# A change to a kernel

A Trainium2 kernel in Tile. Each change is traced through the code before it is run; then its result is given, and at the end why.

## The inputs

From the reference program:

~~~python
kernel_name = 'mk_xattn_ffn_d2_seqx_r4_1a9d7b'
~~~

The reference program's inputs, by name, type and shape:

~~~text
x: float32 [4, 512, 512]
ctx_1024: float32 [4, 512, 256]
L0_xattn_in_proj_w: float32 [512, 256]
L0_xattn_conv_w: float32 [512, 4]
L0_xattn_conv_b: float32 [512]
L0_xattn_x_proj_w: float32 [48, 512]
L0_xattn_dt_proj_w: float32 [512, 16]
L0_xattn_dt_proj_b: float32 [512]
L0_xattn_A_log: float32 [512, 16]
L0_xattn_D: float32 [512]
L0_ffn_gate_weight: float32 [64, 512]
L0_ffn_gate_up_proj: float32 [64, 384, 512]
L0_ffn_down_proj: float32 [64, 512, 192]
L0_ffn_similarity: float32 [64, 64]
L1_xattn_Wq: float32 [512, 2048]
L1_xattn_Wk: float32 [256, 2048]
L1_xattn_Wv: float32 [256, 2048]
L1_xattn_Wo: float32 [2048, 512]
L1_xattn_gq: float32 [128]
L1_xattn_gk: float32 [128]
L1_ffn_w1: float32 [2048, 512]
L1_ffn_w2: float32 [512, 2048]
~~~

## The kernel

This version passes the check below. Parts that the changes do not touch are left out, as marked.

~~~python
from contextlib import ExitStack
import concourse.bass as bass
import concourse.tile as tile
from concourse import mybir
from concourse._compat import with_exitstack
from concourse.masks import make_identity
F32 = mybir.dt.float32
F16 = mybir.dt.float16
BF16 = mybir.dt.bfloat16
I16 = mybir.dt.int16
I32 = mybir.dt.int32
U32 = mybir.dt.uint32
# ... lines 13 to 17 left out
P = 128
B, S, DM = 4, 512, 512
NT = B * S // P
NC = DM // P
CTX = 256
EPS = 1e-5
DS, DC, DR = 16, 4, 16
NG = 4
E, TOPK, SEL, FI = 64, 8, 4, 192
THRESH = 0.5
FL = FI - P
ROOMS = ((352, 2), (328, 4), (312, 8), (300, 12), (292, 16), (284, 24), (276, 30), (268, 36),
         (264, 40), (256, 46), (248, 54), (240, 58), (232, E))
THREE = 40
LESS = [(m - less, end) for (m, end), less in zip(ROOMS, [m for m, _ in ROOMS[1:]] + [0])]
ROOM = [next(m for m, end in ROOMS if i < end) for i in range(E)]
BASE = [2 * i + min(i, THREE) for i in range(E + 1)]
ROWS = [sum(ROOM[:i]) for i in range(E + 1)]
NB = BASE[E]
# ... lines 37 to 43 stand in the diff
class Common:
    def __init__(self, tc, pool):
        nc = tc.nc
        self.tc, self.nc, self.pool = tc, nc, pool
        self.ident = pool.tile([P, P], F32, name="ident")
        make_identity(nc, self.ident)
        self.ones = pool.tile([P, P], F32, name="ones")
        nc.vector.memset(self.ones, 1.0)
        self.half = pool.tile([P, 1], F32, name="mhalf")
        nc.vector.memset(self.half, -0.5)
    def gains(self, w):
        nc, pool = self.nc, self.pool
        g = pool.tile([HD, 2], F32, name="gains")
        nc.gpsimd.dma_start(g[:, 0:1], w["gq"])
        nc.gpsimd.dma_start(g[:, 1:2], w["gk"])
        self.gkq = pool.tile([HD, 1], F32, name="gkq")
        nc.gpsimd.tensor_tensor(self.gkq, g[:, 0:1], g[:, 1:2], ALU.mult)
        nc.gpsimd.tensor_scalar(self.gkq, self.gkq, HD ** -0.5, None, ALU.mult)
def rsqrt(nc, pool, out, v, tag):
    shape = list(out.shape)
    r = pool.tile(shape, F32, name=f"rs_r_{tag}", tag=f"rs_r_{tag}")
    t = pool.tile(shape, F32, name=f"rs_t_{tag}", tag=f"rs_t_{tag}")
    nc.scalar.activation(t, v, AF.Sqrt)
    nc.vector.reciprocal(r, t)
    nc.vector.tensor_tensor(t, r, r, ALU.mult)
    nc.vector.tensor_tensor(t, t, v, ALU.mult)
    nc.vector.tensor_scalar(t, t, -0.5, 1.5, ALU.mult, ALU.add)
    nc.vector.tensor_tensor(out, r, t, ALU.mult)
def layernorm_stats(nc, pool, xs, tag):
    n = len(xs)
    mv = pool.tile([P, n, 2], F32, name=f"mv_{tag}", tag=f"mv_{tag}")
    for i, x in enumerate(xs):
# ... lines 76 to 81 left out
    rsqrt(nc, pool, rstd, ve, tag)
    return mv, rstd
class Plan:
    def __init__(self):
        self.steps, self.count, self.now = [], 0, 0
    def at(self, time, f, *a):
        self.steps.append((time, self.count, f, a))
# ... lines 89 to 95 left out
class Stats:
    def __init__(self, cm, x_all, pool, work):
        self.cm, self.x_all, self.work = cm, x_all, work
# ... lines 99 to 101 left out
    def tile(self, t):
        nc = self.cm.nc
        st = self.work.tile([P, 6], F32, name="s_st")
        nc.vector.bn_stats(st, self.x_all[:, t, :])
        nc.vector.bn_aggr(self.mv[t // NC][:, t % NC, :], st)
# ... lines 107 to 113 left out
class Gate:
    W = E + SEL
    def __init__(self, cm, x_all, w, dr, const, work, rows, turned, psum, stats):
        self.cm, self.x_all, self.dr, self.stats = cm, x_all, dr, stats
# ... lines 118 to 121 left out
        self.four = const.tile([P, TOPK], F32, name="four")
        nc.vector.memset(self.four, 2.0)
        self.s = {}
    def norm(self, t):
        nc = self.nc
        b, i = divmod(t, NC)
        xn = self.s[t] = self.rows.tile([P, DM], F32, name="g_xn")
        nc.scalar.activation(xn, self.x_all[:, t, :], AF.Identity,
                             bias=self.stats.nmr[b][:, i:i + 1],
                             scale=self.stats.rstd[b][:, i:i + 1])
        nc.sync.dma_start(self.dr["xn"][t * P:(t + 1) * P, :], xn)
    def turn(self, t):
# ... lines 134 to 176 left out
def ssm_phase(ctx, cm, x_all, w, kv, router_stats):
    tc, nc = cm.tc, cm.nc
    pool = {n: ctx.enter_context(tc.tile_pool(name=f"a_p{n}", bufs=n)) for n in (1, 2, 3, 4, 5, 6)}
    cp = ctx.enter_context(tc.tile_pool(name="a_const", bufs=1))
    small = ctx.enter_context(tc.tile_pool(name="a_small", bufs=2))
    dp = ctx.enter_context(tc.tile_pool(name="a_dram", bufs=1, space=DRAM))
    ps = ctx.enter_context(tc.tile_pool(name="a_ps", bufs=1, space=PSUM))
    py = ctx.enter_context(tc.tile_pool(name="a_py", bufs=1, space=PSUM))
    pda = ctx.enter_context(tc.tile_pool(name="a_pda", bufs=2, space=PSUM))
    KC = CTX // P
    NP = DS // 2
# ... lines 188 to 218 left out
    for at, rows_ in ((slice(0, DR), slice(0, DR)), (slice(R // 2, R), slice(DR, DR + 2 * DS))):
# ... lines 220 to 253 left out
            nc.tensor.matmul(pin, winT[:, k, c * P:(c + 1) * P], s["ctx"][:, k, DC - 1:],
                             start=k == 0, stop=k == KC - 1)
    def take_conv_0(c):
# ... lines 257 to 262 left out
        nc.scalar.activation(u, pin, AF.Identity, bias=vecs["conv_b"][:, c:c + 1],
                             scale=vecs["conv_w"][:, c, DC - 1:])
# ... lines 265 to 275 left out
    def fold(c):
        t = wsc[c] = pool[3].tile([P, DC, CTX], F32, name="wsc", tag="dBu" if c < 3 else "hc")
        for j in range(DC):
            scale = vecs["conv_w"][:, c, j:j + 1]
# ... lines 280 to 316 left out
    def silu_gz(b):
        s = st[b]
        for c in range(NC):
            gz = pool[5].tile([P, S], F32, name="gz")
            nc.scalar.activation(gz, x_all[:, b * NC + c, :], AF.Silu, bias=s["nmr"][:, c:c + 1],
                                 scale=s["rstd"][:, c:c + 1])
# ... lines 323 to 333 left out
        for name, row in (("bb", g * NG), ("cb", DS + g * NG)):
# ... lines 335 to 374 left out
    def load_wv(n):
        g = n // (S // P) % (H // HG)
        cols = slice(g * HG * HD, (g + 1) * HG * HD)
# ... lines 378 to 382 left out
        at = slice(DC - 1 + kc * P, DC - 1 + (kc + 1) * P)
        for k in range(KC):
            nc.tensor.matmul(pv, st[b]["ctx"][:, k, at], Wv[:, k, :], start=k == 0,
                             stop=k == KC - 1)
# ... lines 387 to 400 left out
    def decays(q, early=False):
        if q < len(seq) and q not in dAs:
# ... lines 403 to 405 left out
            for j in range(2):
                n = 2 * i + j
                nc.scalar.activation(dAs[q][:, j, :], st[b]["delta"][c], AF.Exp,
                                     scale=negA[:, c, n:n + 1])
# ... lines 410 to 436 left out
    def direct(b, c):
        st[b]["Du"] = pool[1].tile([P, S], F32, name="Du")
        nc.scalar.activation(st[b]["Du"], st[b]["u"][c], AF.Copy, scale=vecs["D"][:, c:c + 1])
# ... lines 440 to 450 left out
        t = pool[1].tile([P, NC, P], F32, name="yg")
# ... lines 452 to 498 left out
    keys = Keys(cm, w, kv, cm.k_small, lambda n: pool[1].tile([P, S], F32, name=f"k_{n}",
                                                              tag={"sq": "e", "kT": "wt"}[n]),
                key_bank, lambda b: (st[b]["ctx"], DC - 1))
# ... lines 502 to 578 left out
    for q, (b, c, i) in enumerate(seq):
# ... lines 580 to 585 left out
        if i == 3:
            direct(b, c)
# ... lines 588 to 595 left out
        late = 6 if c == NC - 1 or q < NP else 1
        if i == late + 1:
# ... lines 598 to 600 left out
        if i == late:
# ... lines 602 to 633 left out
def moe_phase(ctx, cm, x_all, w, kv, dr, router_stats, out):
    tc, nc = cm.tc, cm.nc
    keep = ctx.enter_context(tc.tile_pool(name="b_keep", bufs=1))
    dp = ctx.enter_context(tc.tile_pool(name="b_dram", bufs=1, space=DRAM))
    y_dram = dp.tile([ROWS[E], DM], F32, name="y_dram")
    z_dram = dp.tile([NOV * P, DM], F32, name="z_dram")
    r = dict(wk=keep.tile([P, NT, TOPK], F32, name="wk"),
             pos=keep.tile([P, NT, TOPK], I32, name="pos"),
# ... lines 642 to 646 left out
    tern = Ternary(cm, keep, w)
    late = ctx.enter_context(tc.tile_pool(name="b_late", bufs=1))
    with ExitStack() as es:
        more = es.enter_context(tc.tile_pool(name="b_more", bufs=1))
        keys = Keys(cm, w, kv, cm.k_small, None, None, None)
        with tc.manual_schedule(), tc.tile_pool(name="e_w", bufs=4) as wp:
            ex = Experts(cm, w, dr, y_dram, r, wp)
            route(cm, x_all, w, dr, router_stats, r, more, late, keys, ex)
            ctx_k = ex.run(tern, more, late, keys, kv)
        many = nc.values_load(r["many"][0:1, 0:1], min_val=0, max_val=NOV)
# ... lines 657 to 663 stand in the diff
    for t in range(NT):
        for k in range(TOPK):
            combine_slot(cm, gp, x_all, y_dram, wk, pos, t, k)
def combine_slot(cm, pool, x_all, y_dram, wk, pos, t, k):
    nc = cm.nc
    yg = gather(nc, pool, "yg", DM, y_dram[:, :], pos[:, t, k:k + 1])
    nc.vector.scalar_tensor_tensor(x_all[:, t, :], yg, wk[:, t, k:k + 1], x_all[:, t, :],
                                   ALU.mult, ALU.add)
@with_exitstack
def route(ctx, cm, x_all, w, dr, router_stats, r, more, late, keys, ex):
    tc, nc = cm.tc, cm.nc
    cp = ctx.enter_context(tc.tile_pool(name="r_const", bufs=1))
    p2 = ctx.enter_context(tc.tile_pool(name="r_p2", bufs=2))
    p3 = ctx.enter_context(tc.tile_pool(name="r_p3", bufs=3))
    ps = ctx.enter_context(tc.tile_pool(name="r_ps", bufs=1, space=PSUM))
    pt2 = ctx.enter_context(tc.tile_pool(name="r_pt", bufs=2, space=PSUM))
    pl1 = ctx.enter_context(tc.tile_pool(name="r_pl", bufs=1, space=PSUM))
    vec, gp, act, pe = nc.vector, nc.gpsimd, nc.scalar, nc.tensor
    plan = Plan()
    LOW, SL = 11, TOPK
# ... lines 684 to 687 left out
    def iota(shape, name, pattern, mult=0, dtype=I32, long=False):
        t = late.tile(shape, dtype, name=name, tag="hq") if long else cp.tile(shape, dtype, name=name)
        gp.iota(t, pattern=pattern, base=0, channel_multiplier=mult)
        return t
    def cast(t, name, dtype=F32):
        f = c[name] = cp.tile(list(t.shape), dtype, name=name)
# ... lines 694 to 704 left out
    def made(name, shape, pattern, mult=0, dtype=F32):
# ... lines 706 to 719 left out
    router = Gate(cm, x_all, w, dr, cp, p2, p3, pt2, pl1, router_stats)
    nc.sync.dma_start(sim, w["similarity"])
    k_ctx = cp.tile([P, CTX // P, S], F32, name="k_ctx")
    nc.sync.dma_start(k_ctx, w["ctxT"][:, S:2 * S].rearrange("(k p) s -> p k s", p=P))
    keys.load(H // 2, H, late, "hid")
    keys.row = lambda n: cp.tile([P, S], F32, name=f"k_{n}")
    keys.psum = lambda shape, name: pl1.tile(shape, F32, name=name, tag="k")
    keys.ctx = lambda b: (k_ctx, 0)
    heads = list(range(H // 2, H))
    def some_key():
        keys.task(1, heads.pop(0))
    m48 = r["m48"] = more.tile([P, NT, 2, E], F16, name="m48")
    mT = late.tile([E, NT, P], F16, name="mT", tag="Th")
# ... lines 733 to 735 left out
    def count(t):
# ... lines 737 to 740 left out
        h, i = divmod(t, HALF)
# ... lines 742 to 808 left out
        at = slice(h * HALF, (h + 1) * HALF)
# ... lines 810 to 816 left out
        at = slice(h * HALF, (h + 1) * HALF)
        v = p2.tile([P, HALF, TOPK], I32, name="v")
        vec.tensor_scalar(v, top[:, at, :], -1.0, None, ALU.add)
        for out, op, by in ((col, ALU.arith_shift_right, 7), (lin, ALU.bitwise_and, P - 1)):
# ... lines 821 to 834 left out
        act.activation(ot, ol, AF.Copy, scale=c["tok"][:, t:t + 1])
        c["ot", t], c["ob", t] = ot, ob
    def tokens(t):
        if t == 0:
            c["list"] = pt2.tile([P, 3 * E], F32, name="plist", tag="pt")
# ... lines 840 to 854 left out
        ks = cp.tile([E, E], F32, name="keys")
# ... lines 856 to 859 left out
        c["at"] = cp.tile([E, E], F16, name="at")
        vec.tensor_scalar(c["at"], c["e"][0:E, :], place, None, ALU.is_equal)
# ... lines 862 to 867 left out
    def to_places():
# ... lines 869 to 875 left out
        pk = ps.tile([P, 3, E], F32, name="ptok", tag="big1")
# ... lines 877 to 899 left out
    for t in range(2):
        ahead("norm", t)
        ahead("turn", t)
# ... lines 903 to 905 left out
    for t in range(0, NT, 2):
        ahead("turn", t + 2)
# ... lines 908 to 912 left out
        ahead("turn", t + 3)
# ... lines 914 to 965 left out
    plan.run()
    assert not heads
class Keys:
    KC = CTX // P
    KB = S // P
    def __init__(self, cm, w, kv, small, row, psum, ctx, direct=None):
        self.cm, self.nc, self.w, self.kv = cm, cm.nc, w, kv
        self.small, self.row, self.psum, self.ctx, self.direct = small, row, psum, ctx, direct
# ... lines 974 to 980 stand in the diff
                                   self.w["Wk"][:, cols].rearrange("(k p) e -> p k e", p=P))
        for h in range(h0, h1):
            self.wk[h] = t[:, :, (h - h0) * HD:(h - h0 + 1) * HD]
    def task(self, b, h):
        ctx, at = self.ctx(b)
        pk = self.psum([HD, S], "pk")
        for k in range(self.KC):
            self.nc.tensor.matmul(pk, self.wk[h][:, k, :], ctx[:, k, at:at + S], start=k == 0,
                                  stop=k == self.KC - 1)
        self.pk = b, h, pk
    def evict(self, vec=None):
        if self.pk is None:
            return
        b, h, pk = self.pk
        sq, kT = self.row("sq"), self.row("kT")
        self.nc.scalar.activation(sq, pk, AF.Square)
        if vec is None:
            self.nc.scalar.activation(kT, pk, AF.Copy, scale=self.cm.gkq)
        else:
            vec.tensor_scalar(kT, pk, self.cm.gkq, None, ALU.mult)
        self.nc.sync.dma_start(self.kv["k"][b, h], kT)
        self.pk, self.sq = None, (b * H + h, sq)
    def squares(self):
        if self.sq is None:
            return
        i, sq = self.sq
        pss = self.psum([P, self.KB], "kpss")
        for j in range(self.KB):
            self.nc.tensor.matmul(pss[:, j:j + 1], sq[:, j * P:(j + 1) * P], self.cm.ones[:, 0:1],
                                  start=True, stop=True)
        self.sq, self.pss = None, (i, pss)
    def take(self):
        if self.pss is None:
            return
        i, pss = self.pss
# ... lines 1016 to 1022 stand in the diff
        self.pss = None
def gather(nc, pool, name, width, table, index):
    n = index.shape[0]
    t = pool.tile([P, width], F32, name=name)
    nc.gpsimd.indirect_dma_start(out=t[0:n, :], out_offset=None, in_=table,
                                 in_offset=bass.IndirectOffsetOnAxis(ap=index, axis=0))
    return t
class Expert:
    def __init__(self, cm, wp, sp, yp, ps, pg, po, w, xn_dram):
        self.cm, self.nc = cm, cm.nc
        self.wp, self.sp, self.yp, self.ps, self.pg, self.po = wp, sp, yp, ps, pg, po
        self.w, self.xn_dram = w, xn_dram
    def load(self, widx, toks):
        s = {}
        self.load_rows(s, toks)
        self.load_weights(s, widx)
        return s
    def load_rows(self, s, toks):
        s["n"] = [t.shape[0] for t in toks]
        s["xg"] = [gather(self.nc, self.wp, f"xg{min(j, 1)}", DM, self.xn_dram[:, :], t)
                   for j, t in enumerate(toks)]
# ... lines 1044 to 1049 left out
    def turn_x(self, s, j):
# ... lines 1051 to 1082 left out
    def down(self, s, outs):
        nc, n, h, wd, W = self.nc, s["n"], s["h"], s["wd"], DM // 2
        rows = [slice(j * P, j * P + m) for j, m in enumerate(n)]
        halves = slice(0, FL), slice(FL, P)
        narrow = len(n) == 3 and n[2] <= P // 2
        wide = n[:2] if narrow else n
        pos = [self.po.tile([P, DM], F32, name="po") for _ in n]
        for j, m in enumerate(wide):
            nc.tensor.matmul(pos[j][0:m, :], h[:, 0, rows[j]], wd[:, 0, :], start=True, stop=False)
        if narrow:
            parts = [(pos[2][i * FL:i * FL + n[2], 0:W], slice(i * W, (i + 1) * W))
                     for i in range(2)]
            for out, at in parts:
                nc.tensor.matmul(out, h[:, 0, rows[2]], wd[:, 0, at], start=True, stop=False)
            for (out, at), half in zip(parts, halves):
                nc.tensor.matmul(out, h[half, 1, rows[2]], wd[half, 1, at], start=False, stop=True)
        for j, m in enumerate(wide):
            half = halves[j % 2]
            nc.tensor.matmul(pos[j][0:m, :], h[half, 1, rows[j]], wd[half, 1, :], start=False,
                             stop=True)
        for j, (m, out) in enumerate(zip(n, outs)):
            yo = self.yp.tile([P, DM], F32, name="yo")
            if narrow and j == 2:
                for (po, at), half, copy in zip(parts, halves,
# ... lines 1107 to 1110 left out
            else:
                (nc.scalar.copy if j == 1 else nc.vector.tensor_copy)(yo[0:m, :], pos[j][0:m, :])
                nc.sync.dma_start(out, yo[0:m, :])
class Experts:
    def __init__(self, cm, w, dr, y_dram, r, wp):
        self.cm, self.w, self.dr, self.y_dram, self.r, self.wp = cm, w, dr, y_dram, r, wp
# ... lines 1117 to 1126 left out
    def run(self, tern, more, late, keys, kv):
        with ExitStack() as es:
            return self.run_in(es, tern, more, late, keys, kv)
    def run_in(self, ctx, tern, more, late, keys, kv):
        cm, ex, st = self.cm, self.ex, self.st
        tc = cm.tc
        ex.sp = ctx.enter_context(tc.tile_pool(name="e_s", bufs=2))
        ex.yp = ctx.enter_context(tc.tile_pool(name="e_y", bufs=3))
        ex.ps = ctx.enter_context(tc.tile_pool(name="e_ps", bufs=2, space=PSUM))
        ex.pg = ctx.enter_context(tc.tile_pool(name="e_pg", bufs=3, space=PSUM))
        ex.po = ctx.enter_context(tc.tile_pool(name="e_po", bufs=3, space=PSUM))
        tp = ctx.enter_context(tc.tile_pool(name="e_t", bufs=2))
        kp = ctx.enter_context(tc.tile_pool(name="e_k", bufs=1))
        key_list, ctx_k = key_tasks(keys, self.w, kp, late, ex.ps)
        slots, norms = slot_tasks(cm, self.dr, kv, self.r, more, ex.ps)
        tasks = slots + tern.tasks(tp, ex.ps) + norms
# ... lines 1143 to 1147 left out
        for i in range(E + 2):
# ... lines 1149 to 1151 left out
            for m in range(3):
                if 1 <= i <= E:
                    ex.gate_up(st[i - 1], m)
                if i < E:
                    ex.turn_x(st[i], m)
            if i >= 2 and key_list:
                key_list.pop(0)()
            if i >= 2:
                ends = list(range(ROWS[i - 2], ROWS[i - 1], P)) + [ROWS[i - 1]]
                ex.down(st[i - 2], [self.y_dram[r0:r1, :] for r0, r1 in zip(ends, ends[1:])])
                while tasks and done < (i - 1) * many / QUOTA:
                    tasks.pop(0)()
                    done += 1
            keys.squares()
        assert not tasks and not key_list
# ... lines 1167 to 1195 stand in the diff
    vec, gp, act, pe = nc.vector, nc.gpsimd, nc.scalar, nc.tensor
    c = {}
    codes, chosen = r["codes"], r["chosen"]
    wt = r["weights"] = pool.tile([P, NT, E], F32, name="wt")
    tmp = pool.tile([P, NT, E], F32, name="slot_tmp")
    LOW = 11
    top = pool.tile([P, NT, TOPK], F32, name="slot_top")
    def rooms():
        place, room, nov = r["place"], r["room"], r["nov"]
        t = pool.tile([E, 1], F32, name="s_t")
        for n, (less, end) in enumerate(LESS):
            out = room if n == 0 else t
            vec.tensor_scalar(out, place, float(end), float(less), ALU.is_lt, ALU.mult)
# ... lines 1209 to 1214 left out
        first = c["first"] = pool.tile([E, 1], F32, name="s_first")
        for n, (less, end) in enumerate(LESS):
            out = first if n == 0 else t
            vec.tensor_scalar(out, place, float(end), float(less), ALU.min, ALU.mult)
            if n > 0:
                vec.tensor_tensor(first, first, t, ALU.add)
# ... lines 1221 to 1226 left out
        vec.tensor_tensor(first, first, e, ALU.subtract)
# ... lines 1228 to 1231 left out
    def row(name):
        d = pool.tile([E, E], F32, name="s_diag")
        vec.tensor_scalar(d, cm.ident[0:E, 0:E], c[name], None, ALU.mult)
        pp = ps.tile([P, E], F32, name="prow", tag="pt")
        pe.matmul(pp, cm.ones[0:E, :], d, start=True, stop=True)
        c[name] = pool.tile([P, E], F32, name=f"s_{name}_row")
        vec.tensor_copy(c[name], pp)
    def load():
        nc.sync.dma_start(wt, dr["z"][:, :, 0, 0:E].rearrange("t p e -> p t e"))
# ... lines 1241 to 1249 left out
    def remap(q):
        at = slice(q * NC, (q + 1) * NC)
# ... lines 1252 to 1260 left out
    def inside(n):
# ... lines 1262 to 1265 left out
        elif n == 2:
            vec.tensor_tensor(codes, codes, bmid(c["first"], NT), ALU.add)
# ... lines 1268 to 1279 left out
            vec.tensor_reduce(r["wk"][:, :, k:k + 1], tmp, AX.X, ALU.add)
# ... lines 1281 to 1283 left out
        vec.tensor_tensor(r["wk"], r["wk"], f, ALU.mult)
        vec.tensor_scalar(f, top, -1.0, 0.0, ALU.add, ALU.max)
        vec.tensor_copy(r["pos"], f)
    KB = S // P
    late = {b * H + h for b, h in KEYS_LATE}
    cols = []
# ... lines 1290 to 1295 left out
    def key_norms(step):
        if step == 0:
            c["rk"] = pool.tile([P, n], F32, name="krk")
# ... lines 1299 to 1324 left out
def rest(ctx, cm, x_all, w, xn_dram, z_dram, r, many):
    tc, nc = cm.tc, cm.nc
    vec, gp = nc.vector, nc.gpsimd
    cp = ctx.enter_context(tc.tile_pool(name="o_const", bufs=1))
    p2 = ctx.enter_context(tc.tile_pool(name="o_p2", bufs=2))
    shape = [P, NT, TOPK]
    def iota(shape, name, pattern, mult=0, dtype=F32):
# ... lines 1332 to 1344 left out
    with tc.tile_pool(name="o_ps", bufs=1, space=PSUM) as ps:
# ... lines 1346 to 1373 left out
        ef, inner, over, wo, row = (cp.tile(shape, F32, name=f"o_{n}")
# ... lines 1375 to 1396 left out
        pos = cp.tile(shape, I32, name="o_pos")
# ... lines 1398 to 1400 left out
        parts = []
        for name, op, by in (("blk", ALU.arith_shift_right, 7), ("lin", ALU.bitwise_and, P - 1)):
# ... lines 1403 to 1408 left out
        for t in range(NT):
            for k in range(TOPK):
                ob = p2.tile([P, NOV], F16, name="o_ob")
                vec.tensor_scalar(ob, iota_b16, parts[0][:, t, k:k + 1], None, ALU.is_equal)
                ol = p2.tile([P, P], F16, name="o_ol")
                vec.tensor_scalar(ol, iota_p16, parts[1][:, t, k:k + 1], tokf[:, t:t + 1],
                                  ALU.is_equal, ALU.mult)
                nc.tensor.matmul(ptok, ol, ob, start=t == 0 and k == 0,
                                 stop=t == NT - 1 and k == TOPK - 1)
# ... lines 1418 to 1431 left out
    ps = ctx.enter_context(tc.tile_pool(name="o_eps", bufs=1, space=PSUM))
    pg = ctx.enter_context(tc.tile_pool(name="o_pg", bufs=3, space=PSUM))
    ex = Expert(cm, wp, wp, wp, ps, pg, ps, w, xn_dram)
    with tc.For_i(0, many, 1) as i:
        at = wp.tile([P, 2], I32, name="o_at")
        vec.tensor_copy(at[:, 0:1], tok[:, bass.ds(i, 1)])
        vec.tensor_copy(at[:, 1:2], widx[:, bass.ds(i, 1)])
        s = ex.load(at[:, 1:2], [at[:, 0:1]])
        ex.turn_x(s, 0)
# ... lines 1441 to 1443 left out
    combine(cm, x_all, z_dram, wo, pos)
class Ternary:
    def __init__(self, cm, keep, w):
        self.cm, self.w = cm, w
# ... lines 1448 to 1452 left out
    def tasks(self, pool, ps):
        cm, nc = self.cm, self.cm.nc
        L = NC * DH // (2 * NC)
        def load(n, c):
            t = pool.tile([P, L], F32, name="wf")
            if n == 0:
                nc.sync.dma_start(t, self.w["w1T"][c // 2 * P:(c // 2 + 1) * P,
                                                   c % 2 * L:(c % 2 + 1) * L])
            else:
                k = L // DM
                src = self.w["w2T"].rearrange("(k p) o -> p k o", p=P)
                nc.sync.dma_start(t.rearrange("p (k o) -> p k o", k=k),
                                  src[:, c * k:(c + 1) * k, :])
            return t
        loads = [(n, c) for n in range(2) for _ in range(2) for c in range(2 * NC)]
        ready = []
        def fetch():
            if loads:
                ready.append(load(*loads.pop(0)))
        def add(n, c):
            nc.vector.tensor_reduce(self.part[n][:, c:c + 1], ready.pop(0), AX.X, ALU.add,
                                    apply_absolute_value=True)
            fetch()
# ... lines 1476 to 1482 left out
        def round_(n, c):
# ... lines 1484 to 1486 left out
            nc.scalar.activation(self.out[n][:, c * L:(c + 1) * L], t, AF.Copy, bias=-MAGIC)
            fetch()
        nc.vector.tensor_copy(self.identb, cm.ident)
        calls = [(fetch,), (fetch,)]
        for n in range(2):
            calls += [(add, n, c) for c in range(2 * NC)] + [(mean, n)]
            calls += [(round_, n, c) for c in range(2 * NC)]
        return [lambda f=f, a=a: f(*a) for f, *a in calls]
def quantize(nc, out, t, scale):
# ... lines 1496 to 1502 stand in the diff
    pmm = ctx.enter_context(tc.tile_pool(name="c_pmm", bufs=3, space=PSUM))
    psc = ctx.enter_context(tc.tile_pool(name="c_psc", bufs=2, space=PSUM))
    ptr = ctx.enter_context(tc.tile_pool(name="c_ptr", bufs=2, space=PSUM))
    pav = ctx.enter_context(tc.tile_pool(name="c_pav", bufs=1, space=PSUM))
    W4 = HG * HD
    KB = S // P
    NG4 = H // HG
    half = pool[1].tile([P, HG], F32, name="half")
    nc.vector.memset(half, -0.5)
    groups = [(b, g) for b in range(B) for g in range(NG4)]
    heads = [(b, g, h) for b, g in groups for h in range(HG)]
    xnTs, st = {}, {}
    ks, vs, eTs, oTs, es = {}, {}, {}, {}, {}
    rows = [(t, k) for t in range(NT) for k in range(TOPK)]
    ygs = []
    def fetch(n, into=None):
        for _ in range(n):
            t, k = rows.pop(0)
            yg = pool[4].tile([P, DM], F32, name="yg") if into is None else into
            nc.gpsimd.indirect_dma_start(
                out=yg, out_offset=None, in_=y_dram[:, :],
                in_offset=bass.IndirectOffsetOnAxis(ap=pos[:, t, k:k + 1], axis=0))
            ygs.append((yg, t, k))
    def add(n):
        for _ in range(n):
            yg, t, k = ygs.pop(0)
            nc.vector.scalar_tensor_tensor(x_all[:, t, :], yg, wk[:, t, k:k + 1], x_all[:, t, :],
                                           ALU.mult, ALU.add)
    def stats(t, name):
        sts = small.tile([P, 6], F32, name=f"st_{name}")
        nc.vector.bn_stats(sts, x_all[:, t, :])
        mv = small.tile([P, 2], F32, name=f"mv_{name}")
        nc.vector.bn_aggr(mv, sts)
        ve = small.tile([P, 1], F32, name=f"ve_{name}")
        nc.gpsimd.tensor_scalar(ve, mv[:, 1:2], EPS, None, ALU.add)
        rstd = small.tile([P, 1], F32, name=f"rstd_{name}")
        nc.gpsimd.tensor_tensor(rstd, ve, half[:, 0:1], ALU.pow)
        st[name, t] = mv, rstd
    def normed(t, name):
        mv, rstd = st.pop((name, t))
        xn = st[name, t] = pool[1].tile([P, DM], F32, name=f"xn_{name}")
        nc.vector.tensor_scalar(xn, x_all[:, t, :], mv[:, 0:1], rstd, ALU.subtract, ALU.mult)
        return xn
    def turn_x(t):
# ... lines 1547 to 1552 left out
    def load_q(j):
# ... lines 1554 to 1559 left out
    def load_o(b, g):
        s = st[b, g]
        s["Wo"] = pool[2].tile([P, HG, DM], F32, name="Wo")
        nc.sync.dma_start(s["Wo"], w["Wo"][g * W4:(g + 1) * W4, :].rearrange("(h p) e -> p h e",
                                                                             p=P))
    def load_kv(n):
        if n < len(heads):
            b, g, h = heads[n]
            kT = pool[3].tile([HD, S], F32, name="kT")
            nc.sync.dma_start(kT, kv["k"][b, g * HG + h])
            rk = pool[2].tile([HD, S], F32, name="rk")
            first = (b * H + g * HG + h) * KB
            r = kv["r"][first:first + KB, :].rearrange("n p -> (n p)")
            nc.sync.dma_start(rk, r.unsqueeze(0).to_broadcast([HD, S]))
# ... lines 1574 to 1583 stand in the diff
        pq = pmm.tile([P, HG, HD], F32, name="pq", tag="pmm")
        for c in range(NC):
            nc.tensor.matmul(pq.rearrange("p h d -> p (h d)"), xnTs[b * NC + i][:, c, :],
                             s["Wq"][:, c, :], start=c == 0, stop=c == NC - 1)
        sq = pool[1].tile([P, HG, HD], F32, name="sq")
        nc.scalar.activation(sq, pq, AF.Square)
        s["q"] = pq, sq
    def norm_q(b, g):
        pq, sq = st[b, g]["q"]
        ms = small.tile([P, HG], F32, name="qms")
        nc.vector.tensor_reduce(ms, sq, AX.X, ALU.add)
        rq = small.tile([P, HG], F32, name="rq")
        nc.gpsimd.tensor_scalar(ms, ms, 1.0 / HD, EPS, ALU.mult, ALU.add)
        nc.gpsimd.tensor_tensor(rq, ms, half, ALU.pow)
        st[b, g]["q"] = pq, rq
    def scale_q(b, g):
        pq, rq = st[b, g]["q"]
        qn = st[b, g]["q"] = pool[1].tile([P, HG, HD], F32, name="qn")
        nc.vector.tensor_tensor(qn, pq, rq.unsqueeze(2).to_broadcast([P, HG, HD]), ALU.mult)
    def turn_q(b, g, i):
        s = st[b, g]
        if i == 0:
            s["qT"] = pool[2].tile([HD, HG, S], F32, name="qT")
        qn = s.pop("q")
        pt = ptr.tile([P, HG, P], F32, name="pqt", tag="pt")
        for h in range(HG):
            nc.tensor.transpose(pt[:, h, :], qn[:, h, :], cm.ident)
        nc.scalar.copy(s["qT"][:, :, i * P:(i + 1) * P], pt)
    def scores(n, i):
        b, g, h = heads[n]
        pscore = psc.tile([P, S], F32, name="psc")
        nc.tensor.matmul(pscore, st[b, g]["qT"][:, h, i * P:(i + 1) * P], ks[n],
                         start=True, stop=True)
        mx = small.tile([P, 1], F32, name="mx")
        nc.vector.tensor_reduce(mx, pscore, AX.X, ALU.max, negate=True)
        e = pool[3].tile([P, S], F32, name="e")
        tot = small.tile([P, 1], F32, name="tot")
        nc.scalar.activation(e, pscore, AF.Exp, bias=mx, accum_out=tot)
        es[n, i] = e, tot
    def weights(n, i):
# ... lines 1624 to 1626 left out
    def turn(n, i):
        if i == 0:
            eTs[n] = pool[1].tile([P, KB, S], F32, name="eT")
        e, _ = es.pop((n, i))
        pt = ptr.tile([P, KB, P], F32, name="pet", tag="pt")
        for kc in range(KB):
            nc.tensor.transpose(pt[:, kc, :], e[:, kc * P:(kc + 1) * P], cm.ident)
        nc.scalar.copy(eTs[n][:, :, i * P:(i + 1) * P], pt)
    def values(n):
        po = pav.tile([HD, S], F32, name="po")
        eT, v = eTs.pop(n), vs.pop(n)
        for kc in range(KB):
            nc.tensor.matmul(po, v[:, kc, :], eT[:, kc, :], start=kc == 0, stop=kc == KB - 1)
        oTs[n] = pool[7].tile([HD, S], F32, name="oT")
        nc.scalar.copy(oTs[n], po)
    def project(j, i, pool=pmm, tag="pmm"):
        b, g = groups[j]
        px = pool.tile([P, DM], F32, name="px", tag=tag)
        for h in range(HG):
            nc.tensor.matmul(px, oTs[j * HG + h][:, i * P:(i + 1) * P], st[b, g]["Wo"][:, h, :],
                             start=h == 0, stop=h == HG - 1)
        st["px", i] = px
    def take_projected(j, i):
        xv = x_all[:, groups[j][0] * NC + i, :]
# ... lines 1651 to 1653 left out
    w1 = tern.out[0].rearrange("p (c o) -> p c o", c=NC)
    w2 = tern.out[1].rearrange("p (k o) -> p k o", k=NH)
    ff = {}
    def scales(mx, wm, name):
        nc.vector.tensor_scalar(mx, mx, EPS, None, ALU.max)
        sc = small.tile([P, 1], F32, name=f"sc{name}")
        nc.vector.reciprocal(sc, mx)
        nc.vector.tensor_scalar(sc, sc, 127.0, None, ALU.mult)
        de = small.tile([P, 1], F32, name=f"de{name}")
# ... lines 1663 to 1674 left out
    def ffn_xq(t):
        sc, de = ff.pop(t)
        xq = pool[1].tile([P, DM], BF16, name="xq")
        quantize(nc, xq, st.pop(("d", t)), sc)
        ff[t] = de, xq
    def ffn_xT(t):
        de, xq = ff.pop(t)
        xT = pool[1].tile([P, NC, P], BF16, name="Tx")
        turn_b(xT, xq, NC, "x")
        ff[t] = de, xT
    def ffn_up(t, half):
        if half == 0:
            de, xT = ff.pop(t)
            turn = t >= NT - NC and t % 2
            hid = (pool[1] if turn else late).tile([P, DH], F32, name="hid",
# ... lines 1690 to 1693 left out
        hid = ff[t][0]
# ... lines 1695 to 1700 left out
    def ffn_max(t, n):
        hid, hmx = ff[t]
        nc.vector.tensor_reduce(hmx[:, n:n + 1], hid[:, n * CH:(n + 1) * CH], AX.X, ALU.max,
                                apply_absolute_value=True)
    def ffn_h(t):
        hid, hmx = ff.pop(t)
        mx = small.tile([P, 1], F32, name="mxb")
        nc.vector.tensor_reduce(mx, hmx, AX.X, ALU.max)
        turn = t >= NT - NC and t % 2
        hq = (pool[2] if turn else late).tile([P, DH], BF16, name="hq", tag="qT" if turn else "hq")
        ff[t] = hid, hq, *scales(mx, tern.mean[1], "b")
    def ffn_hq(t, n):
        hid, hq, sc, de = ff[t]
        at = slice(n * CH, (n + 1) * CH)
        quantize(nc, hq[:, at], hid[:, at], sc)
    def ffn_hT(t, n):
        hid, hq, sc, de = ff[t]
        if n == 0:
            ff["hT"] = late.tile([P, NH, P], BF16, name="Th")
        turn_b(ff["hT"][:, n * 8:(n + 1) * 8, :], hq[:, n * 8 * P:(n + 1) * 8 * P], 8, "h")
# ... lines 1721 to 1726 left out
    def ffn_y(t):
        *_, de = ff.pop(t)
        po = ff.pop(("po", t))
        y = ff[t] = pool[1].tile([P, DM], F32, name="y", tag="sq" if t >= NT - NC else "xn_d")
        nc.vector.scalar_tensor_tensor(y, po, de, x_all[:, t, :], ALU.mult, ALU.add)
    def store(t):
        nc.sync.dma_start(out[t * P:(t + 1) * P, :], ff.pop(t))
    front, back = {}, {}
    def put(where, u, f, *a):
        where.setdefault(u, []).append((f, *a))
    last = len(groups) - 1
    for n, (b, g, h) in enumerate(heads):
        j = n // HG
        u = n * KB
        if j < last and j > 0:
            after = groups[j + 1]
            put(front, u + 1, queries, *after, h)
            put(back, u + 2, norm_q, *after)
            put(back, u + 3, scale_q, *after)
            put(front, u + 4, turn_q, *after, h)
        if j > 0:
            put(front, u + 4, project, j - 1, h)
            put(back, u + 5, take_projected, j - 1, h)
        if h == 0:
            put(back, u, load_q, j + 2)
            put(back, u + 1, load_o, b, g)
        put(back, u + 3, load_kv, n + 3)
        put(back, u + 3, norm_k, n + 2)
        at = n % H
        if b + 1 < B:
            for k in range(3):
                if 0 <= 3 * (at - 2) + k < NC * TOPK:
                    put(back, u + k, add, 1)
            if 0 <= 3 * (at - 1) < NC * TOPK:
                put(back, u + 2, fetch, min(3, NC * TOPK - 3 * (at - 1)))
            if at >= 11 and at < 15:
                t = (b + 1) * NC + at - 11
                put(back, u + 1, stats, t, "c")
                put(back, u + 3, normed, t, "c")
                put(front, u + 4, turn_x, t)
        if b > 0 and h == 1:
            t = (b - 1) * NC + g
            put(back, u + 2, stats, t, "d")
            put(back, u + 4, ffn_x, t)
            put(back, u + 5, ffn_xq, t)
            put(front, u + 6, ffn_xT, t)
            put(front, u + 7, ffn_up, t, 0)
            put(front, u + 11, ffn_up, t, 1)
            for k, at in enumerate((8, 9, 12, 12)):
                put(back, u + at, ffn_max, t, k)
            put(back, u + 12, ffn_h, t)
            for k in range(4):
                put(back, u + 13 + k // 2, ffn_hq, t, k)
            put(front, u + 14, ffn_hT, t, 0)
            put(front, u + 15, ffn_hT, t, 1)
            put(front, u + 15, ffn_down, t, 0)
            put(front, u + 19, ffn_down, t, 1)
            put(back, u + 20, ffn_y, t)
            put(back, u + 21, store, t)
    def do(where, u):
        for f, *a in where.pop(u, []):
# ... lines 1788 to 1794 stand in the diff
        return (late.tile([P, S], F32, name="k_kT", tag="Th") if n == "kT" else
                pool[1].tile([P, S], F32, name="k_sq", tag="xn_d"))
    def key_bank(shape, name):
        if name == "kpss":
            return pav.tile(shape, F32, name=name, tag="po")
# ... lines 1800 to 1843 stand in the diff
        nc.scalar.copy(rows, pr)
        for b in (2, 3):
            at = (b * H + first) * KB
# ... lines 1847 to 1853 stand in the diff
        f(*a)
    load_q(2)
# ... lines 1856 to 1868 stand in the diff
            scores(n, i)
        if i == 2:
            values(n - 1)
        turn(*divmod(u - 2, KB))
        do(front, u)
        if n < len(heads):
            weights(*divmod(u - 1, KB))
        do(back, u)
        if u == len(heads) * KB:
            weights(*divmod(u - 1, KB))
    values(len(heads) - 1)
    for u in range(u + 1, u + 10):
        do(front, u)
        do(back, u)
    assert not front
    t0 = (B - 1) * NC
    def first(i):
# ... lines 1886 to 1889 left out
    for i in range(2):
        first(i)
# ... lines 1892 to 1894 left out
    for i in range(NC + 1):
# ... lines 1896 to 1920 left out
        if i + 2 < NC:
            first(i + 2)
@with_exitstack
def whole(ctx, tc, io):
    nc = tc.nc
    keep = ctx.enter_context(tc.tile_pool(name="keep", bufs=1))
    x_all = keep.tile([P, NT, DM], F32, name="x_all")
    cm = Common(tc, keep)
    dp = ctx.enter_context(tc.tile_pool(name="kv", bufs=1, space=DRAM))
    kv = dict(v=dp.tile([B, H // HG, P, S // P, HG * HD], F32, name="v_dram"),
              k=dp.tile([B, H, HD, S], F32, name="k_dram"),
              ms=dp.tile([P, B * H * (S // P)], F32, name="ms_dram"),
              r=dp.tile([B * H * (S // P), P], F32, name="r_dram"))
    dr = dict(xn=dp.tile([B * S, DM], F32, name="xn_dram"),
              z=dp.tile([NT, P, 3, Gate.W], F32, name="z_dram"))
    cm.k_small = ctx.enter_context(tc.tile_pool(name="k_small", bufs=2))
    stats = Stats(cm, x_all, keep, cm.k_small)
    with tc.manual_schedule():
        ssm_phase(cm, x_all, io, kv, stats)
    moe_phase(cm, x_all, io, kv, dr, stats, io["out"])
def kernel(**inputs):
# ... lines 1942 to 1949 left out
    cols = np.r_[0:FI, FI + P:2 * FI, FI:FI + P]
# ... lines 1951 to 1987 left out
~~~

## The check

Each version is built for the chip and then run in the instruction-level simulator with its race detector on. The run must end, and the outputs must be finite and agree with the reference within bounds. A version can fail by a data race, a semaphore race, a deadlock, NaN or inf, wrong values, a read of memory that it has not written, or a refusal by the build. The simulator fills memory that was never written with NaN and refuses most reads of bytes that still belong to an earlier tile. Tile gives a tile its slot at its first write; tiles of one tag take their slots in the order in which the code first writes them, while other ready work may be reordered; a deadlock over slots is found when the kernel is built.

## Change 1, to the kernel above

~~~diff
--- before.py
+++ after.py
@@ -37,7 +37,7 @@
 NOV = (B * S * TOPK - (ROOM[-1] - P + 1)) // P
 H, HD = 16, 128
 HG = 4
-KEYS_LATE = [(b, h) for b in (2, 3) for h in range(8, H)]
+KEYS_LATE = [(b, h) for b in (2, 3) for h in range(6, H)]
 DH = 2048
 RESET = 1e30
 MAGIC = 12582912.0
@@ -657,7 +657,7 @@
         with tc.If(many > 0):
             rest(cm, x_all, w, dr["xn"], z_dram, r, many)
     with tc.manual_schedule():
-        attend(cm, x_all, w, kv, y_dram, r["wk"], r["pos"], tern, late, ctx_k, keys.wk, out)
+        attend(cm, x_all, w, kv, y_dram, r["wk"], r["pos"], tern, late, ctx_k, keys, out)
 @with_exitstack
 def combine(ctx, cm, x_all, y_dram, wk, pos):
     gp = ctx.enter_context(cm.tc.tile_pool(name="b_comb", bufs=8))
@@ -974,7 +974,7 @@
         self.wk = {}
         self.pk = self.sq = self.pss = None
     def load(self, h0, h1, pool, tag):
-        t = pool.tile([P, self.KC, (h1 - h0) * HD], F32, name="k_w", tag=tag)
+        t = self.w_tile = pool.tile([P, self.KC, (h1 - h0) * HD], F32, name="k_w", tag=tag)
         for h in range(h0, h1, HG):
             cols = slice(h * HD, min(h + HG, h1) * HD)
             self.nc.sync.dma_start(t[:, :, cols.start - h0 * HD:cols.stop - h0 * HD],
@@ -1016,7 +1016,7 @@
         if self.direct is None:
             ms = self.small.tile([P, self.KB], F32, name="k_ms")
         else:
-            ms, self.direct = self.direct[:, 0:self.KB], self.direct[:, self.KB:]
+            ms = self.direct(*divmod(i, H))
         self.nc.scalar.activation(ms, pss, AF.Copy, bias=EPS, scale=1.0 / HD)
         if self.direct is None:
             self.nc.sync.dma_start(self.kv["ms"][:, i * self.KB:(i + 1) * self.KB], ms)
@@ -1167,29 +1167,23 @@
         return ctx_k
 def key_tasks(keys, w, pool, late, ps):
     nc = keys.nc
-    left = [(b, h) for b in (2, 3) for h in (6, 7)] + [(1, h) for h in range(3, H // 2)]
-    late_b = KEYS_LATE[0][0]
+    left = [(1, h) for h in range(3, H // 2)]
     ctx = {}
     keys.row = lambda n: pool.tile([P, S], F32, name=f"k_{n}")
     keys.psum = lambda shape, name: ps.tile(shape, F32, name=name, tag="pt")
     keys.ctx = lambda b: (ctx[b], 0)
-    def load(b0, h0, b, h):
-        if b != b0:
-            t = ctx[b] = late.tile([P, CTX // P, S], F32, name="k_ctx",
-                                   tag="hq" if b > late_b else "Th")
-            nc.sync.dma_start(t, w["ctxT"][:, b * S:(b + 1) * S].rearrange("(k p) s -> p k s",
-                                                                           p=P))
-        if h // (2 * HG) != h0 // (2 * HG):
-            h0 = h // (2 * HG) * 2 * HG
-            keys.load(h0, h0 + 2 * HG, late, "hid")
+    def load(b, tag):
+        ctx[b] = late.tile([P, CTX // P, S], F32, name="k_ctx", tag=tag)
+        nc.sync.dma_start(ctx[b], w["ctxT"][:, b * S:(b + 1) * S].rearrange("(k p) s -> p k s", p=P))
     def task(n):
         keys.task(*left[n])
         keys.evict()
-        if n + 1 < len(left):
-            load(*left[n], *left[n + 1])
-        else:
-            load(*left[n], late_b, KEYS_LATE[0][1])
-    load(-1, -1, *left[0])
+        if n + 1 == len(left):
+            load(2, "Th")
+            keys.load(H // 2, H, late, "hid")
+    load(1, "Th")
+    keys.load(0, H // 2, late, "hid")
+    load(3, "hq")
     return [lambda n=n: task(n) for n in range(len(left))], ctx
 def slot_tasks(cm, dr, kv, r, pool, ps):
     nc = cm.nc
@@ -1496,7 +1490,7 @@
     nc.vector.tensor_scalar(t, t, scale, MAGIC, ALU.mult, ALU.add)
     nc.gpsimd.tensor_scalar(out, t, -MAGIC, 1.0, ALU.add, ALU.mult)
 @with_exitstack
-def attend(ctx, cm, x_all, w, kv, y_dram, wk, pos, tern, late, ctx_k, wk_k, out):
+def attend(ctx, cm, x_all, w, kv, y_dram, wk, pos, tern, late, ctx_k, made, out):
     tc, nc = cm.tc, cm.nc
     pool = {n: ctx.enter_context(tc.tile_pool(name=f"c_p{n}", bufs=n)) for n in (1, 2, 3, 4, 7)}
     small = ctx.enter_context(tc.tile_pool(name="c_small", bufs=3))
@@ -1574,10 +1568,10 @@
             vs[n] = pool[4].tile([P, KB, HD], F32, name="v")
             nc.sync.dma_start(vs[n], kv["v"][b, g, :, :, h * HD:(h + 1) * HD])
             ks[n] = kT, rk
-    def norm_k(n):
+    def norm_k(n, engine=nc.gpsimd):
         if n < len(heads):
             kT, rk = ks[n]
-            nc.gpsimd.tensor_tensor(kT, kT, rk, ALU.mult)
+            engine.tensor_tensor(kT, kT, rk, ALU.mult)
             ks[n] = kT
     def queries(b, g, i):
         s = st[b, g]
@@ -1788,7 +1782,11 @@
             f(*a)
     n_ms = len(KEYS_LATE) * KB
     ms = pool[1].tile([P, n_ms], F32, name="k_ms")
+    first = KEYS_LATE[0][1]
     inside = [False]
+    def column(b, h):
+        n = ((b - 2) * (H - first) + h - first) * KB
+        return ms[:, n:n + KB]
     def key_row(n):
         if not inside[0]:
             return pool[7].tile([P, S], F32, name=f"k_{n}", tag="oT")
@@ -1800,44 +1798,51 @@
         return (pmm.tile(shape, F32, name=name, tag="pmm") if inside[0] else
                 psc.tile(shape, F32, name=name, tag="psc"))
     keys = Keys(cm, w, kv, small, key_row, key_bank,
-                lambda b: (ctx_k[b], 0), direct=ms)
-    keys.wk = wk_k
-    first = KEYS_LATE[0][1]
+                lambda b: (ctx_k[b], 0), direct=column)
+    keys.wk = made.wk
+    order = [(b, h) for h in list(range(8, H)) + [6, 7] for b in (2, 3)]
+    def load_last():
+        t = made.w_tile[:, :, 0:2 * HD]
+        nc.sync.dma_start(t, w["Wk"][:, first * HD:(first + 2) * HD].rearrange("(k p) e -> p k e",
+                                                                               p=P))
+        for n in range(2):
+            keys.wk[first + n] = t[:, :, n * HD:(n + 1) * HD]
     load_q(0)
-    load_kv(0)
     steps = []
     def later(time, f, *a):
         steps.append((time, len(steps), f, a))
-    GAP, FLIGHT = 1.25, 3.5
+    GAP, FLIGHT, TILE = 1.25, 5, 12
     wide = pool[1].tile([P, KB, S], F32, name="yg_first", tag="eT")
-    for n in range(NC * TOPK):
-        later(n * GAP, fetch, 1, wide[:, n - KB] if KB <= n < 2 * KB else None)
-        later(n * GAP + FLIGHT, add, 1)
     for i in range(NC):
-        end = (i + 1) * TOPK * GAP + FLIGHT
+        for k in range(TOPK):
+            later(i * TILE + k * GAP, fetch, 1, wide[:, k - KB] if k >= KB and i < 2 else None)
+            later(i * TILE + k * GAP + FLIGHT, add, 1)
+        end = i * TILE + TOPK * GAP + FLIGHT - 0.5
         later(end, stats, i, "c")
-        later(end + 2.5, normed, i, "c")
-        later(end + 3, turn_x, i)
-        for g, t in ((0, end + 4), (1, end + 9)):
+        later(end + 2, normed, i, "c")
+        later(end + 2.6, turn_x, i)
+        for g, t in ((0, end + 3.5), (1, end + 8.5)):
             later(t, queries, 0, g, i)
-            later(t + 5.5, norm_q, 0, g)
-            later(t + 8, scale_q, 0, g)
-            later(t + 8.5, turn_q, 0, g, i)
-        later(end + 14, scores, 0, i)
+            later(t + 5, norm_q, 0, g)
+            later(t + 7.3, scale_q, 0, g)
+            later(t + 7.8, turn_q, 0, g, i)
+        later(end + 13, scores, 0, i)
         if i < KB - 1:
-            later(end + 18, weights, 0, i)
+            later(end + 17, weights, 0, i)
         if i < KB - 2:
-            later(end + 19, turn, 0, i)
-    for f, n, time in ((load_q, 1, 6), (load_kv, 1, 12), (load_kv, 2, 18),
-                       (norm_k, 0, 20.5), (norm_k, 1, 30.5), (norm_k, 2, 40.5)):
+            later(end + 18, turn, 0, i)
+    for f, n, time in ((load_kv, 0, 8.1), (load_q, 1, 13.3), (load_kv, 1, 17), (load_kv, 2, 25)):
         later(time, f, n)
+    later(24, load_last)
+    for n in range(3):
+        later(20.5 + 12 * n, norm_k, n, nc.vector)
     def some_keys(b, h):
         keys.task(b, h)
         keys.squares()
         keys.evict()
         keys.take()
     def last_keys():
-        rsqrt(nc, small, ms, ms, "late")
+        rsqrt(nc, pool[1], ms, ms, "late")
         pr = ptr.tile([n_ms, P], F32, name="pkr", tag="pt")
         nc.tensor.transpose(pr, ms, cm.ident)
         rows = pool[1].tile([n_ms, P], F32, name="k_rows", tag="xn_d")
@@ -1847,7 +1852,7 @@
             nc.sync.dma_start(kv["r"][at:at + n_ms // 2, :],
                               rows[(b - 2) * n_ms // 2:(b - 1) * n_ms // 2, :])
     for i in range(H // 2):
-        later(2.6 * i if i < 7 else 22, some_keys, *KEYS_LATE[i])
+        later(2.6 * i if i < 7 else 22, some_keys, *order[i])
     later(26, keys.squares)
     later(26.5, keys.take)
     for *_, f, a in sorted(steps, key=lambda x: x[:2]):
@@ -1856,13 +1861,14 @@
     load_o(0, 0)
     load_kv(3)
     inside[0] = True
-    for i in range(H // 2):
+    rest = order[H // 2:]
+    for i, (b, h) in enumerate(rest):
         u = KB * (i + 1) + 3
-        put(front, u, keys.task, *KEYS_LATE[H // 2 + i])
+        put(front, u, keys.task, b, h)
         put(back, u, keys.evict)
         put(front, u + 1, keys.squares)
         put(back, u + 1, keys.take)
-    put(back, KB * (H // 2 + 1) + 4, last_keys)
+    put(back, KB * (len(rest) + 1) + 4, last_keys)
     for u in range(KB, len(heads) * KB + 2):
         n, i = divmod(u, KB)
         if n < len(heads):
~~~

### Trace

1. Hunks in order.
- `KEYS_LATE`: heads 6..15 of b 2, 3, so 20 entries; `n_ms` = 80.
- `attend` receives `keys` as `made`; `Keys.load` stores `self.w_tile`.
- `take`: `ms = self.direct(*divmod(i, H))`.
- `key_tasks`: `left` = (1,3)..(1,7); contexts under tags "Th" and "hq"; two `keys.load` under "hid".
- `norm_k` gains `engine`.
- `first`, `column`: slices of `ms` [P, 80].
- `order`, `load_last`: a DMA into `made.w_tile[:, :, 0:256]`.
- New step times; `wide` (tag "eT"), pool[4] "yg", q stages, kv loads, PSUM tags "pmm", "psc", "pt".
- `rsqrt` scratch moves from `small` to pool[1].
- The first keys come from `order`; `rest` has 12 entries; `last_keys` moves.

2. `column` against `last_keys`. `first` = 6, so n = ((b-2)*10 + h-6)*4. (2,6) gives 0, (2,15) gives 36, (3,6) gives 40, (3,15) gives 76..80. `last_keys` stores rows 0..40 at (2*16+6)*4 = 152..192 and rows 40..80 at 216..256, the last row of `r_dram` [256, P]. `take` holds i = b*H+h, so `divmod` returns (b, h). `pr` [80, P] has 80 partitions of 512 bytes, inside one bank. `order` covers all 20 pairs, so every column has a writer.

3. `key_tasks`. `load(1,"Th")`, then `keys.load(0,8)`, then `load(3,"hq")`. After task 4, `load(2,"Th")` follows the last reader of ctx[1], and `keys.load(8,16)` follows the readers of heads 3..7. `ctx` is returned as a dict and gains key 2 before `attend`. Is the "hq" slot free early? Before the change, ctx[3] took "hq" after the second key task, also early in `run_in`. The long iota under "hq" belongs to `route`, whose tiles are read in left-out lines or in slot tasks. If a slot task read that iota, the early load on the sync queue could block. Those lines are left out. Five tasks pop within 64 trips, which meets `assert not tasks and not key_list`.

4. `load_last`. `w_tile` is the last `keys.load`: heads 8..15, shape [P, 2, 1024]. Columns 0:256 hold heads 8 and 9. Their readers are `order[0..3]` = (2,8), (3,8), (2,9), (3,9) at times 0, 2.6, 5.2, 7.8. The overwrite is traced at 24, after them. It writes the same tile, so Tile tracks the write-after-read. `order[4..7]` use heads 10 and 11. `keys.wk[6]` and `[7]` pointed at the older tile, and are replaced at 24, before `rest[8..11]` read them. Source columns are 768:1024, shape [P, 2, 256] on both sides.

5. Lifetime of "hid". The last task, (3,7), is i = 11, u = 4*12+3 = 51. The first `ffn_up` has b = 1, h = 1, n = 17, u = 68+7 = 75. `k_kT` inside uses tag "Th", which ctx[2] also holds in `late`. Can both be live? The first inside evict allocates `k_kT` under "Th" at u = 7.
- Before the change: `KEYS_LATE[0:8]` were all b = 2 heads 8..15, done in the preamble. The inside tasks `KEYS_LATE[8:16]` were all b = 3, reading ctx[3] under "hq". ctx[2] was dead before the first inside `k_kT`.
- After the change: `rest` = (2,12), (3,12), (2,13), ..., (2,6), (3,6), (2,7), (3,7). b = 2 tasks run inside at u = 7, 15, 23, 31, 39 and 47.

6. Slots under "Th". `late = ... tile_pool(name="b_late", bufs=1)`, so one slot per tag. ctx[2] comes from `load(2, "Th")`. `key_row` returns `late.tile([P, S], F32, name="k_kT", tag="Th") if n == "kT"` once `inside[0]` is set.
- u = 7 front: `keys.task(2,12)` reads `ctx_k[2]`.
- u = 7 back: `keys.evict` writes `kT` with `activation(kT, pk, AF.Copy, scale=gkq)`. This first write needs the "Th" slot.
- The slot is released only after every reader of ctx[2], and those include the matmuls of (2,13) at u = 15 and (2,7) at u = 47.

7. Does that wait close a cycle? The evict at u = 7 reads `pk` under tag "pmm" (3 slots), so that `pk` stays held until ctx[2] is freed.
- (3,12) at u = 11 takes a second "pmm" slot. Its evict needs "Th" after the first `k_kT`, so it is held too.
- (2,13) at u = 15 takes the third slot, held in the same way.
- (3,13) at u = 19 finds no slot. Tiles of one tag are first written in code order, so `pk` of (2,14) at u = 23 comes after it.
- That matmul reads ctx[2], so ctx[2] is never released.

The cycle rests on slots and tag order alone, so no reordering of other ready work opens it. `queries` and `project` also share "pmm", which frees no slot. The code gives ctx[2] no other tag: `load(2, "Th")` is printed in the diff.

8. Preamble gathers. Tile 0: k = 0..3 use pool[4] "yg", k = 4..7 use `wide`. Tile 1 fetches at 12..15.75, after adds at 5..8.75. `wide[:,0]` is rewritten at 17, after its add at 10. Tile 2 uses "yg" eight times: fetch k = 4 at 29 and add k = 0 at 29 tie. `len(steps)` places add k = 0 first, since it was appended earlier. Four slots suffice. `fetch` and `add` both pop in order. The first `turn` is at end+18 = 32.5, after the last `wide` add at 12+8.75+5 = 25.75.

9. q stages, with end = 14.5, 26.5, 38.5, 50.5. Tile 0, g0: 18, 23, 25.3, 25.8. Tile 0, g1: 23, 28, 30.3, 30.8. At 23 `norm_q(0,0)` is appended before `queries(0,1)`, so the single "sq" slot is read first. Tile 1 `queries` g0 at 30 follows `norm_q` g1 at 28. `queries(0,1,1)` at 35 follows `turn_q` at 30.8. `qn` is written at 25.3, read at 25.8, and next written at 30.3. `scores(0,0)` at 27.5 follows `norm_k(0)` at 20.5. `load_q(1)` at 13.3 precedes 23.

10. kv loads. `rk` has two slots. `load_kv(2)` at 25 follows `norm_k(0)` at 20.5. VectorE `tensor_tensor` on two SBUF tiles, both starting at partition 0, is legal. `load_kv(3)` after the steps needs a fourth `kT` in three slots, freed by the last `scores(0,3)` at 63.5.

11. `last_keys` moves to u = 4*13+4 = 56. The last take is at back 52. The earliest reader of the late rows is `load_kv` for n = 38, put at u = 35*4+3 = 143. The scratch is two [P, 80] tiles of 320 bytes in one slot, against three slots of 256 bytes before.

12. Weighing. Steps 2, 4 and 8 to 11 close. Step 3 leaves one possibility in left-out lines, and it would also be a deadlock. Steps 5 to 7 give a certain fault: ctx[2] and the inside `k_kT` tiles share the single "Th" slot while b = 2 tasks continue to u = 47, with "pmm" closing the cycle. The forecast is a slot deadlock found when the kernel is built.

Verdict before the run: it deadlocks (chance of passing: 4 in 100).

### Result

The version deadlocked.

~~~text
DeadlockException: Deadlock detected!
Tile k_kT_13079 (needed by I-13081, InstActivation from kernel.py::998) is waiting for a slot of tag 'Th' of pool 'b_late' (bufs=1); all of that tag's slots are held by k_ctx_6092.
Tile psc_13121 (needed by I-13122, InstMatmult from kernel.py::1609) is waiting for a slot of tag 'psc' (without tag= or offset=, a tile's tag is its name) of pool 'c_psc' (bufs=2); all of that tag's slots are held by psc_13083, psc_13105.
Tile yg_13153 (needed by I-13156, InstDMACopy from kernel.py::1516) is waiting for a slot of tag 'yg' (without tag= or offset=, a tile's tag is its name) of pool 'c_p4' (bufs=4); all of that tag's slots are held by yg_13045, yg_13049, yg_13145, yg_13149.
If the tiles on a line above must be live at the same time, raise bufs= for their tag or give some of them another tag.
  line 1990, in kernel: with tile.TileContext(nc) as tc:
~~~

## Trying a fix

Step 6 found this: k_kT_13079 waits in `b_late` (bufs=1) for tag 'Th', held by k_ctx_6092, which is ctx[2]. The waits for psc_13121 and yg_13153 follow the stall. The repair must keep the in-loop `kT` off every context's slot; "yg" has a spare.

~~~diff
--- before.py
+++ after.py
@@ -1791,5 +1791,5 @@
         if not inside[0]:
             return pool[7].tile([P, S], F32, name=f"k_{n}", tag="oT")
-        return (late.tile([P, S], F32, name="k_kT", tag="Th") if n == "kT" else
+        return (pool[4].tile([P, S], F32, name="k_kT", tag="yg") if n == "kT" else
                 pool[1].tile([P, S], F32, name="k_sq", tag="xn_d"))
     def key_bank(shape, name):
~~~

The context keeps "Th" until u = 47. In the loop at most three "yg" gathers are live: fetches fall at 4n+2 after that trip's add, and evicts at 4n+3, so `k_kT` takes the fourth slot. It is released by its own store, so no wait points forward. Both shapes are 2048 bytes per partition, so space does not grow. What remains is a race or wrong value that the deadlock hid, for instance around `load_last`; that seems unlikely. Chance of passing: 84 in 100.

The patched version passed the check.

The run confirms that moving the `k_kT` tiles to "yg" removes the deadlock, and that no race or wrong value lay behind it; the patched version was not run on a chip. The patch cures the fault: all of the change stays. It gives up the spare "yg" slot, so a gather at u = 4n+2 may have to wait for the store of the `k_kT` written three steps earlier. That "yg" and "psc" waits only follow the stall is a reading, though the pass agrees with it.

## Why change 1 failed

Tiles that must be live together cannot share a tag with one slot. The rule comes from the message and from how Tile gives a slot at the first write.

Before the change the same lines were safe because the last b = 2 keys ran in the preamble, before `inside[0]` was set. The tasks in the loop were then all b = 3 and read ctx[3] under "hq", so nothing still needed the context under "Th".

On a chip. The build stops while the instructions are being ordered, so no program exists and nothing reaches a chip.

The trace in hindsight. Steps 5 and 6 decided it, and both hold. Step 7 closed the cycle through "pmm", whereas the message names "psc" and "yg". The stall likely came before (3,12) at u = 11, so the "pmm" chain is an argument from the code that no run tested. Step 3 left the early `load(3, "hq")` open on left-out lines. The patched version keeps that load, `load_last` and the new step times, so those doubts are settled for the check.

To carry over. When a change reorders tasks so that a tile is read later than before, find its last reader and list every other tile of its tag first written after the tile itself and before that point. With `bufs=1`, such a first write cannot proceed until that last reader has run. It is a deadlock where that reader in turn waits, directly or through other work, for the held write.
